# A change to a kernel

A Trainium2 kernel in Tile for eight cores. Each change is traced through the code before it is run; then its result is given, and at the end why.

## The inputs

From the reference program:

~~~python
kernel_name = 'mk_recurrent_d1_jaxref_r8_b316b1'
~~~

The reference program's inputs, by name, type and shape, before any split over the cores:

~~~text
L0_attn_u: bfloat16 [4, 256, 256]
L0_attn_W_in: bfloat16 [1156, 256]
L0_attn_W_conv: bfloat16 [640, 1, 4]
L0_attn_b_conv: bfloat16 [640]
L0_attn_dt_bias: bfloat16 [4]
L0_attn_A_log: bfloat16 [4]
L0_attn_D: bfloat16 [4]
L0_attn_norm_w: bfloat16 [512]
L0_attn_W_out: bfloat16 [256, 512]
L0_ffn_wg: bfloat16 [256, 8]
L0_ffn_fc1_w: bfloat16 [8, 256, 1024]
L0_ffn_fc1_b: bfloat16 [8, 1024]
L0_ffn_fc2_w: bfloat16 [8, 1024, 256]
L0_ffn_fc2_b: bfloat16 [8, 256]
~~~

## The kernel

This version passes the check below. Parts that the changes do not touch are left out, as marked.

~~~python
import concourse.bass as bass
import concourse.tile as tile
from concourse import mybir
from concourse.libnrt import PhysicalAddress, get_dma_mask_from_physical, logical_to_physical_core_id
BF = mybir.dt.bfloat16
F32 = mybir.dt.float32
ACT = mybir.ActivationFunctionType
ALU = mybir.AluOpType
AX = mybir.AxisListType
ET = mybir.EngineType
GROUPS = [list(range(8))]
COLS = ((0, 128), (128, 256))
def input_shard_spec():
    e8 = ("core_a", "core_b", "hbm")
    return {
        "L0_ffn_fc1_w": (e8, None, None),
        "L0_ffn_fc1_b": (e8, None),
        "L0_ffn_fc2_w": (e8, None, None),
        "L0_ffn_fc2_b": (e8, None),
        "L0_attn_dt_bias": ("hbm",),
        "L0_attn_A_log": ("hbm",),
        "L0_attn_D": ("hbm",),
        "L0_attn_norm_w": ("hbm",),
        "L0_attn_W_out": (None, "hbm"),
    }
def route(arm, r):
    chip = arm.logical - arm.logical % 8
    here = logical_to_physical_core_id(arm.logical, arm.node_id_4, trn_type="TRN2")
    there = logical_to_physical_core_id(chip + r, arm.node_id_4, trn_type="TRN2")
    pa = PhysicalAddress.from_phys(there, node_id=arm.node_id_4)
    return dict(pid=pa.pnc, routing_id=pa.rid, dma_engine_mask=get_dma_mask_from_physical(here, there))
def lanes(arm, src, dst):
    chip = arm.logical - arm.logical % 8
    a, b = (logical_to_physical_core_id(chip + r, arm.node_id_4, trn_type="TRN2") for r in (src, dst))
    return get_dma_mask_from_physical(a, b).bit_count()
def kernel(tc, ins, outs):
# ... lines 37 to 40 left out
    V, S, G, T = nc.vector, nc.scalar, nc.gpsimd, nc.tensor
    with tc.sbuf_pool(name="sb", bufs=1) as sb, tc.psum_pool(name="ps", bufs=1) as ps:
        def pst(tag, name, shape=(128, 512), dtype=F32):
            return ps.tile(list(shape), dtype, name=name, tag=tag, bufs={"t": 2, "l": 1, "g": 2, "m": 3}[tag])
        def sbt(name, shape, dtype=BF):
            return sb.tile(list(shape), dtype, name=name)
# ... lines 47 to 50 left out
        winz = sbt("winz", [128, 2, 256])
        wdt = sbt("wdt", [2, 256])
        wcv = sbt("wcv", [128, 5, 4])
        fc1 = sbt("fc1", [128, 2, 1024])
        fc2 = sbt("fc2", [128, 8, 256])
        wout = sbt("wout", [128, 2, 256])
        nwr = sbt("nwr", [2, 128])
        dpar = sbt("dpar", [128, 2])
        alog = sbt("alog", [128, 2])
        dtb = sbt("dtb", [128, 2])
        b1 = sbt("b1", [128, 8])
        b2 = sbt("b2", [128, 256])
        bcv = sbt("bcv", [1, 640])
        ident = sbt("ident", [128, 128])
        ustr = sbt("ustr", [128, 128])
        lstr = sbt("lstr", [128, 128])
        n256 = sbt("n256", [128, 128])
        maskn = sbt("maskn", [128, 128])
        iota = sbt("iota", [128, 256])
        uif = sbt("uif", [128, 128])
        zero = sbt("zero", [128, 512])
        ones = sbt("ones", [128, 256])
        mean_w = sbt("mean_w", [128, 128])
        epst = sbt("epst", [128, 1], F32)
# ... lines 75 to 79 left out
        bcx = sbt("bcx", [128, 384])
# ... lines 81 to 86 left out
        full = sbt("full", [128, 8, 256])
        def bc128(ap):
            return ap[:].unsqueeze(0).to_broadcast([128, 2])
        G.memset(b2[:], 0.0)
# ... lines 91 to 111 left out
        ENG = {ET.PE, ET.Activation, ET.DVE, ET.Pool}
        with tc.manual_schedule(engines=ENG):
# ... lines 114 to 126 left out
            V.memset(xpre[:, :, 0:4], 0.0)
            V.memset(bcx[:], 0.0)
            csb = sbt("csb", [128, 2, 128])
            V.memset(csb[:], 0.0)
            wgs = sbt("wgs", [128, 2, 3, 10])
            V.memset(wgs[:, :, 0, 9:10], 1.0)
            V.memset(wgs[:, :, 1:3, 9:10], 0.0)
            vpid = nc.vector.partition_id()
            notme = sbt("notme", [128, 8], F32)
            V.memset(notme[:], 1.0)
            V.tensor_copy(out=notme[:, bass.ds(vpid, 1)], in_=c01[:, 0:1])
            vb = vpid // 2
            ppid = nc.tensor.partition_id()
            pb = ppid // 2
            pp = ppid % 2
            def tri(out_, in_, step, cm, op, fill, n=128):
                G.affine_select(out=out_, in_=in_, pattern=[[step, n]], compare_op=op, fill=fill, base=0, channel_multiplier=cm)
            tri(ident[:], ones[:, 0:128], -1, 1, ALU.is_equal, 0.0)
            G.iota(iota[:], pattern=[[1, 256]], base=-256, channel_multiplier=0, allow_small_or_imprecise_dtypes=True)
            tri(ustr[:], ones[:, 0:128], 1, -1, ALU.is_gt, 0.0)
            tri(lstr[:], ones[:, 0:128], -1, 1, ALU.is_gt, 0.0)
            G.tensor_scalar(out=n256[:], in0=ident[:], scalar1=-256.0, scalar2=None, op0=ALU.mult)
            tri(uif[:], ones[:, 0:128], 1, -1, ALU.is_ge, 0.0)
            t2 = sbt("t2", [128, 2])
            G.tensor_tensor(out=t2[:], in0=ident[:, 0:2], in1=ident[:, 2:4], op=ALU.add)
            G.tensor_tensor(out=t2[:], in0=t2[:], in1=ident[:, 4:6], op=ALU.add)
            sel = sbt("sel", [128, 2, 128])
            G.tensor_copy(out=sel[:], in_=t2[:].unsqueeze(2).to_broadcast([128, 2, 128]))
            G.tensor_scalar(out=maskn[:], in0=lstr[:], scalar1=-1e30, scalar2=None, op0=ALU.mult)
            dz = pst("m", "dz")
            def dummy(n, w=512):
                for _ in range(n):
                    T.matmul(dz[:, 0:w], zero[:, 0:128], zero[:, 0:w], start=True, stop=True)
            dummy(2)
            st = sbt("st", [128, 8, 6], F32)
            xT = sbt("xT", [128, 2, 1024])
            lg_sb = sbt("lgs", [128, 8, 10], F32)
            def x_t(q, e):
                tp = pst("t" if q < 2 else "m", f"xtp{q}", (128, 2, 256), BF)
                for k in range(2):
                    for jj in range(2):
                        T.transpose(tp[:, k, jj * 128:(jj + 1) * 128], x[:, 2 * q + jj, k * 128:(k + 1) * 128], ident[:])
                if e is S:
                    S.copy(out=xT[:, :, q * 256:(q + 1) * 256], in_=tp[:])
                else:
                    V.tensor_copy(out=xT[:, :, q * 256:(q + 1) * 256], in_=tp[:])
            def stats(j):
                V.bn_stats(out=st[:, j, :], in_=x[:, j, :])
            x_t(0, S)
# ... lines 176 to 193 left out
            lg = pst("l", "lg", (128, 8, 30))
            def logits(q):
                for j in (2 * q, 2 * q + 1):
                    for k in range(2):
                        T.matmul(lg[:, j, :], xT[:, k, j * 128:(j + 1) * 128], wgs[:, k].rearrange("p t e -> p (t e)"),
                                 start=(k == 0), stop=(k == 1))
# ... lines 200 to 208 left out
            sj = sbt("sj", [128, 256])
            def square(j):
                S.activation(out=sj[:], in_=x[:, j, :], func=ACT.Square, accum_out=ss[:, j - 4:j - 3])
            for k in range(2):
                T.transpose(wbp[:, k, 256:384], winx[:, 2, k * 128:(k + 1) * 128], ident[:])
            wdr = sbt("wdr", [128, 2, 2], F32)
            wds = sbt("wds", [128, 2, 2, 2])
            wdmS = sbt("wdmS", [128, 2], F32)
            square(4)
            S.copy(out=wdT[:], in_=wbp[:, :, 384:386])
            square(5)
            for j in range(6, 8):
                square(j)
            dummy(4)
            V.tensor_reduce(out=lg_sb[:], in_=lg[:].rearrange("p n (t e) -> p n e t", t=3), axis=AX.X, op=ALU.add)
            gt = sbt("gt", [128, 8, 8])
            V.tensor_tensor(out=gt[:], in0=lg_sb[:, :, 0:8], in1=lg_sb[:, :, 8:9].to_broadcast([128, 8, 8]), op=ALU.is_gt)
            smv = lg_sb[:, 4:8, 9:10]
            V.tensor_scalar(out=st[:, 4:8, 1:2], in0=smv, scalar1=1.0 / 256.0, scalar2=None, op0=ALU.mult)
            mu = sbt("mu", [128, 8, 1], F32)
            df = sbt("df", [128, 8, 1], F32)
# ... lines 230 to 259 left out
            P = sbt("P", [128, 8, 256])
            def onehot(e, j):
                e.tensor_scalar(out=P[:, j, :], in0=iota[:], scalar1=posc[:, j:j + 1], scalar2=None, op0=ALU.is_equal)
            V.tensor_tensor(out=m2[:], in0=m2[:], in1=df[:], op=ALU.add)
            onehot(G, 7)
            onehot(V, 0)
            for k in range(2):
                for t in range(2):
                    T.transpose(wbp[:, k, t * 128:(t + 1) * 128], winx[:, t, k * 128:(k + 1) * 128], ident[:])
            dt_p = pst("m", "dt_p", (128, 2, 4))
            S.activation(out=lv[:], in_=m2[:, :, 0], func=ACT.Ln, scale=1.0 / 256.0, bias=epst[:])
            S.activation(out=rs[:], in_=lv[:], func=ACT.Exp, scale=-0.5)
            aug = sbt("aug", [128, 8, 6])
            S.copy(out=aug[:, :, 0], in_=rs[:])
            S.copy(out=winT[:, :, 256:640], in_=wbp[:, :, 0:384])
            wcx = sbt("wcx", [128, 3, 4])
            S.copy(out=wcx[:, 2, :], in_=wcv[:, 4, :])
            S.copy(out=wcx[:, 0:2, :], in_=wcv[:, bass.ds(apar * 2, 2), :])
            S.copy(out=bcx[0:1, 0:256], in_=bcv[:, bass.ds(apar * 256, 256)])
            S.copy(out=bcx[0:1, 256:384], in_=bcv[:, 512:640])
            aexp = sbt("aexp", [128, 2], F32)
            S.activation(out=aexp[:], in_=alog[:], func=ACT.Exp)
            dps = [pst("g", f"dp{i}", (128, 256)) for i in range(2)]
            PT = sbt("PT", [128, 2, 1024])
            def p_t(j, i):
                T.transpose(ptp[i][:, j * 128:(j + 1) * 128], P[:, j, i * 128:(i + 1) * 128], ident[:])
            def disp(j):
                for i in range(2):
                    T.matmul(dps[i][:], P[:, j, i * 128:(i + 1) * 128], x[:, j, :], start=(j == 0), stop=(j == 7))
            dv0, dv, da, de, du, dl, dd, dr, dq, dt = [sbt("sp%d" % i, [128, 4], F32) for i in range(10)]
            v22 = lambda t: t[:].rearrange("p (j h) -> p j h", j=2)
            m1 = sbt("m1", [128, 8], F32)
            qd = sbt("qd", [128, 8, 9], F32)
            onehot(V, 1)
            onehot(V, 2)
            V.tensor_tensor(out=mu[:], in0=st[:, :, 1:2], in1=st[:, :, 4:5], op=ALU.add)
            onehot(V, 3)
            onehot(V, 4)
            V.scalar_tensor_tensor(out=nmr[:], in0=mu[:, :, 0], scalar=-0.5, in1=rs[:], op0=ALU.mult, op1=ALU.mult)
            V.tensor_tensor(out=aug[:, :, 1], in0=rs[:], in1=aug[:, :, 0], op=ALU.subtract)
            V.tensor_copy(out=aug[:, :, 2], in_=nmr[:])
            V.tensor_tensor(out=aug[:, :, 3], in0=nmr[:], in1=aug[:, :, 2], op=ALU.subtract)
            onehot(V, 5)
            onehot(V, 6)
            for j in range(4):
                disp(j)
            for j in range(2):
                for k in range(2):
                    T.matmul(dt_p[:, j, :], xT[:, k, bass.ds(pb * 256 + j * 128, 128)], wds[:, k].rearrange("p t h -> p (t h)"),
                             start=(k == 0), stop=(k == 1))
            disp(4)
            disp(5)
            V.tensor_reduce(out=m1[:], in_=lg_sb[:, :, 0:8], axis=AX.X, op=ALU.max)
            V.tensor_reduce(out=v22(dv0), in_=dt_p[:].rearrange("p j (t h) -> p j h t", t=2), axis=AX.X, op=ALU.add)
            V.tensor_tensor(out=qd[:], in0=lg_sb[:, :, 0:9], in1=m1[:].unsqueeze(2).to_broadcast([128, 8, 9]), op=ALU.subtract)
            V.tensor_tensor(out=v22(dv), in0=v22(dv0), in1=rs[:, bass.ds(vb * 2, 2)].unsqueeze(2).to_broadcast([128, 2, 2]), op=ALU.mult)
            V.tensor_tensor(out=qd[:], in0=qd[:], in1=rs[:].unsqueeze(2).to_broadcast([128, 8, 9]), op=ALU.mult)
            V.tensor_tensor(out=v22(dv), in0=v22(dv), in1=dtb[:].unsqueeze(1).to_broadcast([128, 2, 2]), op=ALU.add)
            V.scalar_tensor_tensor(out=da[:], in0=dv[:], scalar=-1.0, in1=dv[:], op0=ALU.mult, op1=ALU.min)
            disp(6)
            sl_p = pst("l", "sl_p", (128, 2, 4))
            for i in range(2):
                for jj in range(8):
                    T.matmul(sl_p[:, i, :], P[:, jj, i * 128:(i + 1) * 128], aug[:, jj, 0:4], start=(jj == 0), stop=(jj == 7))
            disp(7)
            sl = sbt("sl", [128, 4], F32)
            ex = sbt("ex", [128, 8, 9], F32)
            S.activation(out=de[:], in_=da[:], func=ACT.Exp)
            dn = sbt("dn", [128, 2, 256])
            V.tensor_scalar(out=du[:], in0=de[:], scalar1=1.0, scalar2=None, op0=ALU.add)
            V.tensor_reduce(out=sl[:], in_=sl_p[:].rearrange("p i (a t) -> p (i a) t", t=2), axis=AX.X, op=ALU.add)
            V.tensor_scalar(out=dn[:, 0, :], in0=dps[0][:], scalar1=sl[:, 0:1], scalar2=sl[:, 1:2], op0=ALU.mult, op1=ALU.add)
            S.activation(out=ex[:], in_=qd[:], func=ACT.Exp)
            S.activation(out=dl[:], in_=du[:], func=ACT.Ln)
            S.activation(out=dn[:, 1, :], in_=dps[1][:], func=ACT.Identity, scale=sl[:, 2:3], bias=sl[:, 3:4])
            S.preload_act_table_set("gelu_apprx_tanh_and_others")
            ptp = [pst("t" if i == 0 else "l", f"ptp{i}", (128, 1024), BF) for i in range(2)]
            for i in range(2):
                for j in range(5):
                    p_t(j, i)
            dT = sbt("dT", [128, 2, 256])
            dtp = pst("t", "dtp", (128, 2, 256), BF)
            for i in range(2):
                for k in range(2):
                    T.transpose(dtp[:, k, i * 128:(i + 1) * 128], dn[:, i, k * 128:(k + 1) * 128], ident[:])
            wzp = pst("m", "wzp", (128, 2, 256), BF)
            for k in range(2):
                for t in range(2):
                    T.transpose(wzp[:, k, t * 128:(t + 1) * 128], winz[:, t, k * 128:(k + 1) * 128], ident[:])
            nw_p = pst("m", "nw_p", (128, 2), BF)
            T.transpose(nw_p[:], nwr[:], ident[0:2, 0:2])
            wop = pst("m", "wop", (128, 2, 256), BF)
            for c in range(2):
                for t in range(2):
                    T.transpose(wop[:, c, t * 128:(t + 1) * 128], wout[:, t, c * 128:(c + 1) * 128], ident[:])
            nwc = sbt("nwc", [128, 2], F32)
            b1f = sbt("b1f", [128, 8], F32)
            G.tensor_copy(out=b1f[:], in_=b1[:])
            diag = sbt("diag", [128, 12, 128])
            def mk_diag(t0, t1):
                n = (t1 - t0) * 4
                G.tensor_tensor(out=diag[:, t0 * 4:t1 * 4], in0=ident[:].unsqueeze(1).to_broadcast([128, n, 128]),
                                in1=wcx[:, t0:t1].rearrange("p t k -> p (t k)").unsqueeze(2).to_broadcast([128, n, 128]), op=ALU.mult)
            mk_diag(2, 3)
            oth = sbt("oth", [128, 8, 8], F32)
            om = sbt("om", [128, 8], F32)
            z8 = sbt("z8", [128, 8], F32)
            gs = sbt("gs", [128, 8], F32)
            ga = sbt("ga", [128, 8], F32)
            G.tensor_tensor(out=oth[:], in0=ex[:, :, 0:8], in1=notme[:].unsqueeze(1).to_broadcast([128, 8, 8]), op=ALU.mult)
            mk_diag(0, 2)
            xnm = sbt("xnm", [128, 2, 256])
            def own_norm(j):
                V.tensor_scalar(out=xnm[:, j, :], in0=x[:, bass.ds(vb * 2 + j, 1), :].rearrange("p a f -> p (a f)"),
                                scalar1=rs[:, bass.ds(vb * 2 + j, 1)], scalar2=nmr[:, bass.ds(vb * 2 + j, 1)],
                                op0=ALU.mult, op1=ALU.add)
            own_norm(0)
            V.tensor_copy(out=dT[:], in_=dtp[:])
            own_norm(1)
            V.tensor_scalar(out=nwc[:], in0=nw_p[:], scalar1=128.0 ** 0.5, scalar2=None, op0=ALU.mult)
            V.tensor_reduce(out=z8[:], in_=ex[:, :, 0:8], axis=AX.X, op=ALU.add)
            V.tensor_reduce(out=om[:], in_=oth[:], axis=AX.X, op=ALU.max)
            V.tensor_tensor(out=gs[:], in0=ex[:, :, 8], in1=om[:], op=ALU.add)
            V.scalar_tensor_tensor(out=gs[:], in0=z8[:], scalar=1e-9, in1=gs[:], op0=ALU.mult, op1=ALU.max)
            V.reciprocal(out=gs[:], in_=gs[:])
            V.tensor_tensor(out=ga[:], in0=ex[:, :, 8], in1=gs[:], op=ALU.mult)
            G.tensor_copy(out=aug[:, :, 4], in_=ga[:])
            G.tensor_tensor(out=aug[:, :, 5], in0=ga[:], in1=aug[:, :, 4], op=ALU.subtract)
            G.memset(full[:], 0.0)
            mtp = pst("m", "mtp", (128, 2, 2, 128), BF)
            zs = sbt("zs", [128, 2, 256])
            zt = sbt("zt", [128, 2, 256])
            xmT = sbt("xmT", [128, 2, 256])
            def mamba_t():
                for j in range(2):
                    for k in range(2):
                        T.transpose(mtp[:, k, j, :], xnm[:, j, k * 128:(k + 1) * 128], ident[:])
                V.tensor_copy(out=xmT[:], in_=mtp[:].rearrange("p k j l -> p k (j l)"))
            def softplus():
                V.tensor_scalar(out=dd[:], in0=du[:], scalar1=-1.0, scalar2=1e-30, op0=ALU.add, op1=ALU.add)
                V.tensor_copy(out=PT[:, 0, :], in_=ptp[0][:])
                V.reciprocal(out=dr[:], in_=dd[:])
                V.tensor_tensor(out=dr[:], in0=dr[:], in1=de[:], op=ALU.mult)
                V.tensor_copy(out=winT[:, :, 0:256], in_=wzp[:])
                V.scalar_tensor_tensor(out=dq[:], in0=dl[:], scalar=1e-30, in1=dr[:], op0=ALU.add, op1=ALU.mult)
                V.scalar_tensor_tensor(out=dt[:], in0=dv[:], scalar=0.0, in1=dq[:], op0=ALU.max, op1=ALU.add)
                V.scalar_tensor_tensor(out=adt[:], in0=v22(dt), scalar=-1.0,
                                       in1=aexp[:].unsqueeze(1).to_broadcast([128, 2, 2]), op0=ALU.mult, op1=ALU.mult)
            adt = sbt("adt", [128, 2, 2], F32)
            def proj(ts):
                xp = pst("m", f"xp{ts[0]}", (128, 2, 256))
                for i, t in enumerate(ts):
                    for k in range(2):
                        T.matmul(xp[:, i, :], winT[:, k, 256 + t * 128:384 + t * 128], xmT[:, k, :], start=(k == 0), stop=(k == 1))
                V.tensor_copy(out=xpre[:, ts[0]:ts[0] + len(ts), 4:260], in_=xp[:, 0:len(ts), :])
            xc = sbt("xc", [128, 2, 256])
            bc = sbt("bc", [64, 2, 256])
            th = sbt("th", [128, 4, 256])
            hT = sbt("hT", [128, 8, 256])
            def ffn1(mm):
                hp = pst("g", f"hp{mm}", (128, 2, 256))
                for i in range(2):
                    m = mm * 2 + i
                    for k in range(2):
                        T.matmul(hp[:, i, :], fc1[:, k, m:1024:8], dT[:, k, :], start=(k == 0), stop=(k == 1))
                for i in range(2):
                    m = mm * 2 + i
                    S.activation(out=hT[:, m, :], in_=hp[:, i, :], func=ACT.Gelu_apprx_tanh, bias=b1f[:, m:m + 1])
            woT = sbt("woT", [128, 2, 256])
            for c in range(2):
                S.activation(out=woT[:, c, :], in_=wop[:, c, :], func=ACT.Copy, scale=nwc[:, c:c + 1])
            ffn1(0)
            mamba_t()
            for i in range(2):
                for j in range(5, 8):
                    p_t(j, i)
            ffn1(1)
            softplus()
            ffn1(2)
            proj((2,))
            proj((0, 1))
            ffn1(3)
            ads = sbt("ads", [128, 2, 3, 2])
            ar = sbt("ar", [128, 2, 2], F32)
            G.tensor_copy(out=ads[:, :, 0, :], in_=adt[:])
            G.tensor_tensor(out=ar[:], in0=adt[:], in1=ads[:, :, 0, :], op=ALU.subtract)
            G.tensor_copy(out=ads[:, :, 1, :], in_=ar[:])
            G.tensor_tensor(out=ads[:, :, 2, :], in0=ar[:], in1=ads[:, :, 1, :], op=ALU.subtract)
            cown = sbt("cown", [128, 2, 2], F32)
            zp = pst("m", "zp", (128, 2, 256))
            for t in range(2):
                for k in range(2):
                    T.matmul(zp[:, t, :], winT[:, k, t * 128:(t + 1) * 128], xmT[:, k, :], start=(k == 0), stop=(k == 1))
            S.activation(out=zt[:], in_=zp[:], func=ACT.Tanh, scale=0.5)
            bcp = pst("m", "bcp", (128, 256))
            for k in range(4):
                T.matmul(bcp[:], diag[:, 8 + k, :], xpre[:, 2, 1 + k:257 + k], start=(k == 0), stop=False)
            T.matmul(bcp[:], bcx[:, 256:384], ones[:], start=False, stop=True)
            cc_p = pst("t", "cc_p", (128, 2, 3, 2))
            av = lambda j: ads[:, j].rearrange("p t h -> p (t h)")
            T.matmul(cc_p[:, 0].rearrange("p t h -> p (t h)"), uif[:], av(0), start=True, stop=True)
            T.matmul(cc_p[:, 1].rearrange("p t h -> p (t h)"), uif[:], av(1), start=True, stop=False)
            T.matmul(cc_p[:, 1].rearrange("p t h -> p (t h)"), ones[:, 0:128], av(0), start=False, stop=True)
            V.tensor_reduce(out=cown[:], in_=cc_p[:].rearrange("p j t h -> p j h t"), axis=AX.X, op=ALU.add)
            V.scalar_tensor_tensor(out=zs[:], in0=zt[:], scalar=1.0, in1=zp[:], op0=ALU.add, op1=ALU.mult)
            csv = csb[:, :, 0:6].rearrange("p j (t h) -> p j t h", t=3)
            cr1 = sbt("cr1", [128, 2, 2], F32)
            bias = sbt("bias", [128, 2, 2], F32)
            G.tensor_copy(out=csv[:, :, 0, :], in_=cown[:])
            G.tensor_tensor(out=cr1[:], in0=cown[:], in1=csv[:, :, 0, :], op=ALU.subtract)
            G.tensor_copy(out=csv[:, :, 1, :], in_=cr1[:])
            G.tensor_tensor(out=csv[:, :, 2, :], in0=cr1[:], in1=csv[:, :, 1, :], op=ALU.subtract)
            G.tensor_scalar(out=bias[:], in0=cown[:], scalar1=-1.0, scalar2=None, op0=ALU.mult)
            dph = sbt("dph", [128, 2], F32)
            G.tensor_scalar(out=dph[:], in0=dpar[:], scalar1=0.5, scalar2=None, op0=ALU.mult)
            dI = sbt("dI", [128, 2, 128])
            G.tensor_tensor(out=dI[:], in0=ident[:].unsqueeze(1).to_broadcast([128, 2, 128]),
                            in1=dph[:].unsqueeze(2).to_broadcast([128, 2, 128]), op=ALU.mult)
            cp = pst("m", "cp", (128, 2, 256))
            for t in range(2):
# ... lines 480 to 501 left out
            eo = sbt("eo", [128, 2, 256])
            def ffn2(i):
                ep = pst("g", f"ep{i}", (128, 256))
                T.matmul(ep[:], ones[:, 0:128], b2[:], start=True, stop=False)
                for m in range(8):
                    T.matmul(ep[:], hT[:, m, i * 128:(i + 1) * 128], fc2[:, m, :], start=False, stop=(m == 7))
                if i == 0:
                    V.tensor_scalar(out=eo[:, i, :], in0=ep[:], scalar1=gc[:, i:i + 1], scalar2=None, op0=ALU.mult)
                else:
                    S.activation(out=eo[:, i, :], in_=ep[:], func=ACT.Copy, scale=gc[:, i:i + 1])
            ffn2(0)
            g_p = pst("m", "g_p", (128, 384))
            T.matmul(g_p[:, 0:256], bc[:, 0, 0:128], bc[:, 1, :], start=True, stop=True)
            T.matmul(g_p[:, 256:384], bc[:, 0, 128:256], bc[:, 1, 128:256], start=True, stop=True)
            Gm = sbt("Gm", [128, 384])
            V.tensor_scalar(out=Gm[:], in0=g_p[:], scalar1=0.125, scalar2=None, op0=ALU.mult)
            E = sbt("E", [128, 2, 384])
            for h in range(2):
                dif = pst("m", f"dif{h}", (128, 384))
                T.matmul(dif[:, 0:256], sel[:, h, :], cT[:], start=True, stop=False)
                T.matmul(dif[:, 256:384], sel[:, h, :], cT[:, 128:256], start=False, stop=False)
                T.matmul(dif[:].rearrange("p (b l) -> p b l", b=3)[:, 0:3:2, :], ident[:],
                         maskn[:].unsqueeze(1).to_broadcast([128, 2, 128]), start=False, stop=True)
                S.activation(out=E[:, h, 0:256], in_=dif[:, 0:256], func=ACT.Exp, bias=bias[:, 0, h:h + 1])
                S.activation(out=E[:, h, 256:384], in_=dif[:, 256:384], func=ACT.Exp, bias=bias[:, 1, h:h + 1])
            xkp = pst("t", "xkp", (128, 4, 128), BF)
            for j in range(2):
                for h in range(2):
                    T.transpose(xkp[:, j * 2 + h, :], xc[:, h, j * 128:(j + 1) * 128], ident[:])
            xtk = sbt("xtk", [128, 4, 128])
            V.tensor_tensor(out=xtk[:], in0=xkp[:], in1=dt[:].unsqueeze(2).to_broadcast([128, 4, 128]), op=ALU.mult)
            ffn2(1)
            MT = sbt("MT", [128, 2, 384])
            for h in range(2):
                V.tensor_tensor(out=MT[:, h, :], in0=E[:, h, :], in1=Gm[:], op=ALU.mult)
            y_p = pst("m", "y_p", (128, 2, 256))
            for h in range(2):
                T.matmul(y_p[:, h, :], dI[:, h, :], xc[:, h, :], start=True, stop=False)
                T.matmul(y_p[:, h, :], xtk[:, h, :], MT[:, h, 0:256], start=False, stop=False)
                T.matmul(y_p[:, h, 128:256], xtk[:, 2 + h, :], MT[:, h, 256:384], start=False, stop=True)
            gT = sbt("gT", [128, 2, 256])
            V.tensor_tensor(out=gT[:], in0=y_p[:], in1=zs[:], op=ALU.mult)
            gsq = sbt("gsq", [128, 2, 256])
            so_p = pst("m", "so_p", (128, 256))
            mo_p = pst("t", "mo_p", (128, 1))
            V.tensor_tensor(out=gsq[:], in0=gT[:], in1=gT[:], op=ALU.mult)
            def scatter(q):
                c0, c1 = COLS[q]
                for a, b, tag, e in ((0, 4, "g", S), (4, 6, "g", S), (6, 8, "t", V)):
                    yp = pst(tag, f"yp{q}{a}", (128, b - a, c1 - c0))
                    for j in range(a, b):
                        for c in range(2):
                            T.matmul(yp[:, j - a, :], PT[:, c, j * 128:(j + 1) * 128], eo[:, c, c0:c1],
                                     start=(c == 0), stop=(c == 1))
                    if e is V:
                        V.tensor_copy(out=ysend[q][:, a:b, :], in_=yp[:])
                    else:
                        S.copy(out=ysend[q][:, a:b, :], in_=yp[:])
# ... lines 560 to 569 left out
        with tc.collective(replica_groups=GROUPS, shared_outs=[yrecv[0][:], yrecv[1][:], srecv[:]], sems=4, stream="a") as cc:
# ... lines 571 to 579 left out
            cc.wait_inc(yb, n, acquire=[yrecv[1][:]])
            cc.wait_inc(done, nc.gpsimd.remote_dma_broadcast_local_sem_inc, acquire_for_writing=[ysend[0][:]], block_collective=True)
        with tc.manual_schedule(engines=ENG):
            st_p = pst("m", "st_p", (128, 256))
# ... lines 584 to 600 left out
            for q in range(2):
# ... lines 602 to 606 left out
                S.activation(out=ft[:, c0:c1], in_=fy[:], func=ACT.Tanh, scale=0.5)
            def fa_(q):
                qs = slice(*COLS[q])
                V.scalar_tensor_tensor(out=fa[:, qs], in0=ft[:, qs], scalar=1.0, in1=fys[q][:], op0=ALU.add, op1=ALU.mult)
            def dlt_(q):
                qs = slice(*COLS[q])
                V.scalar_tensor_tensor(out=dlt[:, qs], in0=st_p[:, qs], scalar=rrs[:], in1=fa[:, qs], op0=ALU.mult, op1=ALU.mult)
            def fin_(q):
                qs = slice(*COLS[q])
                V.tensor_tensor(out=fin[:, qs], in0=dlt[:, qs], in1=xo[:, qs], op=ALU.add)
# ... lines 617 to 622 left out
        with tc.collective(replica_groups=GROUPS, shared_outs=[full[:]], sems=4, stream="b") as cc:
            for arm in tc.SwitchCoreId([ET.Pool]):
# ... lines 625 to 627 left out
                if me == 0:
                    for q in range(4):
                        cc.wait_inc(cc.sems[q], sum(lanes(arm, r, 0) for r in range(8)), acquire=[full[q * 32:q * 32 + 32]])
        outr = out[:].flatten_outer_dims().rearrange("(n p) d -> p n d", p=128)
        for q in range(4):
            nc.sync.dma_start(out=outr[q * 32:q * 32 + 32], in_=full[q * 32:q * 32 + 32])
~~~

## The check

Each version is built for the chip and then run in the instruction-level simulator with its race detector on. The run must end, and the outputs must be finite and agree with the reference within bounds. A version can fail by a data race, a semaphore race, a deadlock, NaN or inf, wrong values, a read of memory that it has not written, or a refusal by the build. The simulator fills memory that was never written with NaN and refuses most reads of bytes that still belong to an earlier tile. Tile gives a tile its slot at its first write; tiles of one tag take their slots in the order in which the code first writes them, while other ready work may be reordered; a deadlock over slots is found when the kernel is built.

## Change 1, to the kernel above

~~~diff
--- before.py
+++ after.py
@@ -63,9 +63,8 @@
         bcv = sbt("bcv", [1, 640])
         ident = sbt("ident", [128, 128])
         ustr = sbt("ustr", [128, 128])
-        lstr = sbt("lstr", [128, 128])
         n256 = sbt("n256", [128, 128])
-        maskn = sbt("maskn", [128, 128])
+        msk = sbt("msk", [128, 384])
         iota = sbt("iota", [128, 256])
         uif = sbt("uif", [128, 128])
         zero = sbt("zero", [128, 512])
@@ -136,6 +135,8 @@
             V.memset(notme[:], 1.0)
             V.tensor_copy(out=notme[:, bass.ds(vpid, 1)], in_=c01[:, 0:1])
             vb = vpid // 2
+            vpar = vpid % 2
+            ab = apid // 2
             ppid = nc.tensor.partition_id()
             pb = ppid // 2
             pp = ppid % 2
@@ -144,7 +145,6 @@
             tri(ident[:], ones[:, 0:128], -1, 1, ALU.is_equal, 0.0)
             G.iota(iota[:], pattern=[[1, 256]], base=-256, channel_multiplier=0, allow_small_or_imprecise_dtypes=True)
             tri(ustr[:], ones[:, 0:128], 1, -1, ALU.is_gt, 0.0)
-            tri(lstr[:], ones[:, 0:128], -1, 1, ALU.is_gt, 0.0)
             G.tensor_scalar(out=n256[:], in0=ident[:], scalar1=-256.0, scalar2=None, op0=ALU.mult)
             tri(uif[:], ones[:, 0:128], 1, -1, ALU.is_ge, 0.0)
             t2 = sbt("t2", [128, 2])
@@ -152,7 +152,9 @@
             G.tensor_tensor(out=t2[:], in0=t2[:], in1=ident[:, 4:6], op=ALU.add)
             sel = sbt("sel", [128, 2, 128])
             G.tensor_copy(out=sel[:], in_=t2[:].unsqueeze(2).to_broadcast([128, 2, 128]))
-            G.tensor_scalar(out=maskn[:], in0=lstr[:], scalar1=-1e30, scalar2=None, op0=ALU.mult)
+            G.tensor_scalar(out=msk[:, 0:128], in0=uif[:], scalar1=0.125, scalar2=None, op0=ALU.mult)
+            G.memset(msk[:, 128:256], 0.125)
+            G.tensor_copy(out=msk[:, 256:384], in_=msk[:, 0:128])
             dz = pst("m", "dz")
             def dummy(n, w=512):
                 for _ in range(n):
@@ -215,10 +217,10 @@
             wds = sbt("wds", [128, 2, 2, 2])
             wdmS = sbt("wdmS", [128, 2], F32)
             square(4)
-            S.copy(out=wdT[:], in_=wbp[:, :, 384:386])
             square(5)
             for j in range(6, 8):
                 square(j)
+            S.copy(out=wdT[:], in_=wbp[:, :, 384:386])
             dummy(4)
             V.tensor_reduce(out=lg_sb[:], in_=lg[:].rearrange("p n (t e) -> p n e t", t=3), axis=AX.X, op=ALU.add)
             gt = sbt("gt", [128, 8, 8])
@@ -272,13 +274,6 @@
             aug = sbt("aug", [128, 8, 6])
             S.copy(out=aug[:, :, 0], in_=rs[:])
             S.copy(out=winT[:, :, 256:640], in_=wbp[:, :, 0:384])
-            wcx = sbt("wcx", [128, 3, 4])
-            S.copy(out=wcx[:, 2, :], in_=wcv[:, 4, :])
-            S.copy(out=wcx[:, 0:2, :], in_=wcv[:, bass.ds(apar * 2, 2), :])
-            S.copy(out=bcx[0:1, 0:256], in_=bcv[:, bass.ds(apar * 256, 256)])
-            S.copy(out=bcx[0:1, 256:384], in_=bcv[:, 512:640])
-            aexp = sbt("aexp", [128, 2], F32)
-            S.activation(out=aexp[:], in_=alog[:], func=ACT.Exp)
             dps = [pst("g", f"dp{i}", (128, 256)) for i in range(2)]
             PT = sbt("PT", [128, 2, 1024])
             def p_t(j, i):
@@ -299,6 +294,10 @@
             V.tensor_tensor(out=aug[:, :, 1], in0=rs[:], in1=aug[:, :, 0], op=ALU.subtract)
             V.tensor_copy(out=aug[:, :, 2], in_=nmr[:])
             V.tensor_tensor(out=aug[:, :, 3], in0=nmr[:], in1=aug[:, :, 2], op=ALU.subtract)
+            xnm = sbt("xnm", [128, 2, 256])
+            for j in range(2):
+                S.activation(out=xnm[:, j, :], in_=x[:, bass.ds(ab * 2 + j, 1), :].rearrange("p a f -> p (a f)"), func=ACT.Identity,
+                             scale=rs[:, bass.ds(ab * 2 + j, 1)], bias=nmr[:, bass.ds(ab * 2 + j, 1)])
             onehot(V, 5)
             onehot(V, 6)
             for j in range(4):
@@ -309,13 +308,20 @@
                              start=(k == 0), stop=(k == 1))
             disp(4)
             disp(5)
+            V.tensor_reduce(out=v22(dv0), in_=dt_p[:].rearrange("p j (t h) -> p j h t", t=2), axis=AX.X, op=ALU.add)
             V.tensor_reduce(out=m1[:], in_=lg_sb[:, :, 0:8], axis=AX.X, op=ALU.max)
-            V.tensor_reduce(out=v22(dv0), in_=dt_p[:].rearrange("p j (t h) -> p j h t", t=2), axis=AX.X, op=ALU.add)
+            V.tensor_tensor(out=v22(dv), in0=v22(dv0), in1=rs[:, bass.ds(vb * 2, 2)].unsqueeze(2).to_broadcast([128, 2, 2]), op=ALU.mult)
             V.tensor_tensor(out=qd[:], in0=lg_sb[:, :, 0:9], in1=m1[:].unsqueeze(2).to_broadcast([128, 8, 9]), op=ALU.subtract)
-            V.tensor_tensor(out=v22(dv), in0=v22(dv0), in1=rs[:, bass.ds(vb * 2, 2)].unsqueeze(2).to_broadcast([128, 2, 2]), op=ALU.mult)
-            V.tensor_tensor(out=qd[:], in0=qd[:], in1=rs[:].unsqueeze(2).to_broadcast([128, 8, 9]), op=ALU.mult)
             V.tensor_tensor(out=v22(dv), in0=v22(dv), in1=dtb[:].unsqueeze(1).to_broadcast([128, 2, 2]), op=ALU.add)
             V.scalar_tensor_tensor(out=da[:], in0=dv[:], scalar=-1.0, in1=dv[:], op0=ALU.mult, op1=ALU.min)
+            V.tensor_tensor(out=qd[:], in0=qd[:], in1=rs[:].unsqueeze(2).to_broadcast([128, 8, 9]), op=ALU.mult)
+            S.activation(out=de[:], in_=da[:], func=ACT.Exp)
+            V.tensor_scalar(out=du[:], in0=de[:], scalar1=1.0, scalar2=None, op0=ALU.add)
+            wcx = sbt("wcx", [128, 3, 4])
+            S.copy(out=wcx[:, 2, :], in_=wcv[:, 4, :])
+            S.copy(out=wcx[:, 0:2, :], in_=wcv[:, bass.ds(apar * 2, 2), :])
+            aexp = sbt("aexp", [128, 2], F32)
+            S.activation(out=aexp[:], in_=alog[:], func=ACT.Exp)
             disp(6)
             sl_p = pst("l", "sl_p", (128, 2, 4))
             for i in range(2):
@@ -324,34 +330,35 @@
             disp(7)
             sl = sbt("sl", [128, 4], F32)
             ex = sbt("ex", [128, 8, 9], F32)
-            S.activation(out=de[:], in_=da[:], func=ACT.Exp)
             dn = sbt("dn", [128, 2, 256])
-            V.tensor_scalar(out=du[:], in0=de[:], scalar1=1.0, scalar2=None, op0=ALU.add)
+            S.activation(out=ex[:], in_=qd[:], func=ACT.Exp)
+            S.activation(out=dl[:], in_=du[:], func=ACT.Ln)
             V.tensor_reduce(out=sl[:], in_=sl_p[:].rearrange("p i (a t) -> p (i a) t", t=2), axis=AX.X, op=ALU.add)
             V.tensor_scalar(out=dn[:, 0, :], in0=dps[0][:], scalar1=sl[:, 0:1], scalar2=sl[:, 1:2], op0=ALU.mult, op1=ALU.add)
-            S.activation(out=ex[:], in_=qd[:], func=ACT.Exp)
-            S.activation(out=dl[:], in_=du[:], func=ACT.Ln)
             S.activation(out=dn[:, 1, :], in_=dps[1][:], func=ACT.Identity, scale=sl[:, 2:3], bias=sl[:, 3:4])
             S.preload_act_table_set("gelu_apprx_tanh_and_others")
-            ptp = [pst("t" if i == 0 else "l", f"ptp{i}", (128, 1024), BF) for i in range(2)]
-            for i in range(2):
-                for j in range(5):
-                    p_t(j, i)
+            mtp = pst("m", "mtp", (128, 2, 2, 128), BF)
+            zs = sbt("zs", [128, 2, 256])
+            zt = sbt("zt", [128, 2, 256])
+            xmT = sbt("xmT", [128, 2, 256])
+            for j in range(2):
+                for k in range(2):
+                    T.transpose(mtp[:, k, j, :], xnm[:, j, k * 128:(k + 1) * 128], ident[:])
+            V.tensor_copy(out=xmT[:], in_=mtp[:].rearrange("p k j l -> p k (j l)"))
+            wop = pst("t", "wop", (128, 2, 256), BF)
+            wzp = pst("m", "wzp", (128, 2, 256), BF)
+            for k in range(2):
+                for t in range(2):
+                    T.transpose(wzp[:, k, t * 128:(t + 1) * 128], winz[:, t, k * 128:(k + 1) * 128], ident[:])
+            for c in range(2):
+                for t in range(2):
+                    T.transpose(wop[:, c, t * 128:(t + 1) * 128], wout[:, t, c * 128:(c + 1) * 128], ident[:])
             dT = sbt("dT", [128, 2, 256])
             dtp = pst("t", "dtp", (128, 2, 256), BF)
             for i in range(2):
                 for k in range(2):
                     T.transpose(dtp[:, k, i * 128:(i + 1) * 128], dn[:, i, k * 128:(k + 1) * 128], ident[:])
-            wzp = pst("m", "wzp", (128, 2, 256), BF)
-            for k in range(2):
-                for t in range(2):
-                    T.transpose(wzp[:, k, t * 128:(t + 1) * 128], winz[:, t, k * 128:(k + 1) * 128], ident[:])
-            nw_p = pst("m", "nw_p", (128, 2), BF)
-            T.transpose(nw_p[:], nwr[:], ident[0:2, 0:2])
-            wop = pst("m", "wop", (128, 2, 256), BF)
-            for c in range(2):
-                for t in range(2):
-                    T.transpose(wop[:, c, t * 128:(t + 1) * 128], wout[:, t, c * 128:(c + 1) * 128], ident[:])
+            V.tensor_copy(out=dT[:], in_=dtp[:])
             nwc = sbt("nwc", [128, 2], F32)
             b1f = sbt("b1f", [128, 8], F32)
             G.tensor_copy(out=b1f[:], in_=b1[:])
@@ -368,43 +375,6 @@
             ga = sbt("ga", [128, 8], F32)
             G.tensor_tensor(out=oth[:], in0=ex[:, :, 0:8], in1=notme[:].unsqueeze(1).to_broadcast([128, 8, 8]), op=ALU.mult)
             mk_diag(0, 2)
-            xnm = sbt("xnm", [128, 2, 256])
-            def own_norm(j):
-                V.tensor_scalar(out=xnm[:, j, :], in0=x[:, bass.ds(vb * 2 + j, 1), :].rearrange("p a f -> p (a f)"),
-                                scalar1=rs[:, bass.ds(vb * 2 + j, 1)], scalar2=nmr[:, bass.ds(vb * 2 + j, 1)],
-                                op0=ALU.mult, op1=ALU.add)
-            own_norm(0)
-            V.tensor_copy(out=dT[:], in_=dtp[:])
-            own_norm(1)
-            V.tensor_scalar(out=nwc[:], in0=nw_p[:], scalar1=128.0 ** 0.5, scalar2=None, op0=ALU.mult)
-            V.tensor_reduce(out=z8[:], in_=ex[:, :, 0:8], axis=AX.X, op=ALU.add)
-            V.tensor_reduce(out=om[:], in_=oth[:], axis=AX.X, op=ALU.max)
-            V.tensor_tensor(out=gs[:], in0=ex[:, :, 8], in1=om[:], op=ALU.add)
-            V.scalar_tensor_tensor(out=gs[:], in0=z8[:], scalar=1e-9, in1=gs[:], op0=ALU.mult, op1=ALU.max)
-            V.reciprocal(out=gs[:], in_=gs[:])
-            V.tensor_tensor(out=ga[:], in0=ex[:, :, 8], in1=gs[:], op=ALU.mult)
-            G.tensor_copy(out=aug[:, :, 4], in_=ga[:])
-            G.tensor_tensor(out=aug[:, :, 5], in0=ga[:], in1=aug[:, :, 4], op=ALU.subtract)
-            G.memset(full[:], 0.0)
-            mtp = pst("m", "mtp", (128, 2, 2, 128), BF)
-            zs = sbt("zs", [128, 2, 256])
-            zt = sbt("zt", [128, 2, 256])
-            xmT = sbt("xmT", [128, 2, 256])
-            def mamba_t():
-                for j in range(2):
-                    for k in range(2):
-                        T.transpose(mtp[:, k, j, :], xnm[:, j, k * 128:(k + 1) * 128], ident[:])
-                V.tensor_copy(out=xmT[:], in_=mtp[:].rearrange("p k j l -> p k (j l)"))
-            def softplus():
-                V.tensor_scalar(out=dd[:], in0=du[:], scalar1=-1.0, scalar2=1e-30, op0=ALU.add, op1=ALU.add)
-                V.tensor_copy(out=PT[:, 0, :], in_=ptp[0][:])
-                V.reciprocal(out=dr[:], in_=dd[:])
-                V.tensor_tensor(out=dr[:], in0=dr[:], in1=de[:], op=ALU.mult)
-                V.tensor_copy(out=winT[:, :, 0:256], in_=wzp[:])
-                V.scalar_tensor_tensor(out=dq[:], in0=dl[:], scalar=1e-30, in1=dr[:], op0=ALU.add, op1=ALU.mult)
-                V.scalar_tensor_tensor(out=dt[:], in0=dv[:], scalar=0.0, in1=dq[:], op0=ALU.max, op1=ALU.add)
-                V.scalar_tensor_tensor(out=adt[:], in0=v22(dt), scalar=-1.0,
-                                       in1=aexp[:].unsqueeze(1).to_broadcast([128, 2, 2]), op0=ALU.mult, op1=ALU.mult)
             adt = sbt("adt", [128, 2, 2], F32)
             def proj(ts):
                 xp = pst("m", f"xp{ts[0]}", (128, 2, 256))
@@ -426,19 +396,45 @@
                     m = mm * 2 + i
                     S.activation(out=hT[:, m, :], in_=hp[:, i, :], func=ACT.Gelu_apprx_tanh, bias=b1f[:, m:m + 1])
             woT = sbt("woT", [128, 2, 256])
-            for c in range(2):
+            def wo_scale(c):
                 S.activation(out=woT[:, c, :], in_=wop[:, c, :], func=ACT.Copy, scale=nwc[:, c:c + 1])
+            proj((2,))
+            V.tensor_copy(out=winT[:, :, 0:256], in_=wzp[:])
+            proj((0, 1))
+            nw_p = pst("m", "nw_p", (128, 2), BF)
+            T.transpose(nw_p[:], nwr[:], ident[0:2, 0:2])
+            V.tensor_scalar(out=nwc[:], in0=nw_p[:], scalar1=128.0 ** 0.5, scalar2=None, op0=ALU.mult)
+            V.tensor_scalar(out=dd[:], in0=du[:], scalar1=-1.0, scalar2=1e-30, op0=ALU.add, op1=ALU.add)
+            V.tensor_reduce(out=z8[:], in_=ex[:, :, 0:8], axis=AX.X, op=ALU.add)
+            V.reciprocal(out=dr[:], in_=dd[:])
+            V.tensor_reduce(out=om[:], in_=oth[:], axis=AX.X, op=ALU.max)
+            V.tensor_tensor(out=dr[:], in0=dr[:], in1=de[:], op=ALU.mult)
+            V.tensor_tensor(out=gs[:], in0=ex[:, :, 8], in1=om[:], op=ALU.add)
+            V.scalar_tensor_tensor(out=dq[:], in0=dl[:], scalar=1e-30, in1=dr[:], op0=ALU.add, op1=ALU.mult)
+            V.scalar_tensor_tensor(out=gs[:], in0=z8[:], scalar=1e-9, in1=gs[:], op0=ALU.mult, op1=ALU.max)
+            V.scalar_tensor_tensor(out=dt[:], in0=dv[:], scalar=0.0, in1=dq[:], op0=ALU.max, op1=ALU.add)
+            V.reciprocal(out=gs[:], in_=gs[:])
+            V.scalar_tensor_tensor(out=adt[:], in0=v22(dt), scalar=-1.0,
+                                   in1=aexp[:].unsqueeze(1).to_broadcast([128, 2, 2]), op0=ALU.mult, op1=ALU.mult)
+            V.tensor_tensor(out=ga[:], in0=ex[:, :, 8], in1=gs[:], op=ALU.mult)
+            V.tensor_copy(out=bcx[0:1, 0:256], in_=bcv[:, bass.ds(vpar * 256, 256)])
+            V.tensor_copy(out=bcx[0:1, 256:384], in_=bcv[:, 512:640])
+            ptp = [pst("t" if i == 0 else "l", f"ptp{i}", (128, 1024), BF) for i in range(2)]
             ffn1(0)
-            mamba_t()
-            for i in range(2):
-                for j in range(5, 8):
-                    p_t(j, i)
+            wo_scale(0)
             ffn1(1)
-            softplus()
+            zp = pst("m", "zp", (128, 2, 256))
+            for t in range(2):
+                for k in range(2):
+                    T.matmul(zp[:, t, :], winT[:, k, t * 128:(t + 1) * 128], xmT[:, k, :], start=(k == 0), stop=(k == 1))
+            wo_scale(1)
             ffn1(2)
-            proj((2,))
-            proj((0, 1))
+            for j in range(8):
+                p_t(j, 1)
             ffn1(3)
+            for j in range(8):
+                p_t(j, 0)
+            V.tensor_copy(out=PT[:, 0, :], in_=ptp[0][:])
             ads = sbt("ads", [128, 2, 3, 2])
             ar = sbt("ar", [128, 2, 2], F32)
             G.tensor_copy(out=ads[:, :, 0, :], in_=adt[:])
@@ -446,10 +442,6 @@
             G.tensor_copy(out=ads[:, :, 1, :], in_=ar[:])
             G.tensor_tensor(out=ads[:, :, 2, :], in0=ar[:], in1=ads[:, :, 1, :], op=ALU.subtract)
             cown = sbt("cown", [128, 2, 2], F32)
-            zp = pst("m", "zp", (128, 2, 256))
-            for t in range(2):
-                for k in range(2):
-                    T.matmul(zp[:, t, :], winT[:, k, t * 128:(t + 1) * 128], xmT[:, k, :], start=(k == 0), stop=(k == 1))
             S.activation(out=zt[:], in_=zp[:], func=ACT.Tanh, scale=0.5)
             bcp = pst("m", "bcp", (128, 256))
             for k in range(4):
@@ -470,6 +462,8 @@
             G.tensor_copy(out=csv[:, :, 1, :], in_=cr1[:])
             G.tensor_tensor(out=csv[:, :, 2, :], in0=cr1[:], in1=csv[:, :, 1, :], op=ALU.subtract)
             G.tensor_scalar(out=bias[:], in0=cown[:], scalar1=-1.0, scalar2=None, op0=ALU.mult)
+            G.tensor_copy(out=aug[:, :, 4], in_=ga[:])
+            G.tensor_tensor(out=aug[:, :, 5], in0=ga[:], in1=aug[:, :, 4], op=ALU.subtract)
             dph = sbt("dph", [128, 2], F32)
             G.tensor_scalar(out=dph[:], in0=dpar[:], scalar1=0.5, scalar2=None, op0=ALU.mult)
             dI = sbt("dI", [128, 2, 128])
@@ -514,14 +508,12 @@
             T.matmul(g_p[:, 0:256], bc[:, 0, 0:128], bc[:, 1, :], start=True, stop=True)
             T.matmul(g_p[:, 256:384], bc[:, 0, 128:256], bc[:, 1, 128:256], start=True, stop=True)
             Gm = sbt("Gm", [128, 384])
-            V.tensor_scalar(out=Gm[:], in0=g_p[:], scalar1=0.125, scalar2=None, op0=ALU.mult)
+            V.tensor_tensor(out=Gm[:], in0=g_p[:], in1=msk[:], op=ALU.mult)
             E = sbt("E", [128, 2, 384])
             for h in range(2):
                 dif = pst("m", f"dif{h}", (128, 384))
-                T.matmul(dif[:, 0:256], sel[:, h, :], cT[:], start=True, stop=False)
-                T.matmul(dif[:, 256:384], sel[:, h, :], cT[:, 128:256], start=False, stop=False)
-                T.matmul(dif[:].rearrange("p (b l) -> p b l", b=3)[:, 0:3:2, :], ident[:],
-                         maskn[:].unsqueeze(1).to_broadcast([128, 2, 128]), start=False, stop=True)
+                T.matmul(dif[:, 0:256], sel[:, h, :], cT[:], start=True, stop=True)
+                T.matmul(dif[:, 256:384], sel[:, h, :], cT[:, 128:256], start=True, stop=True)
                 S.activation(out=E[:, h, 0:256], in_=dif[:, 0:256], func=ACT.Exp, bias=bias[:, 0, h:h + 1])
                 S.activation(out=E[:, h, 256:384], in_=dif[:, 256:384], func=ACT.Exp, bias=bias[:, 1, h:h + 1])
             xkp = pst("t", "xkp", (128, 4, 128), BF)
@@ -533,7 +525,7 @@
             ffn2(1)
             MT = sbt("MT", [128, 2, 384])
             for h in range(2):
-                V.tensor_tensor(out=MT[:, h, :], in0=E[:, h, :], in1=Gm[:], op=ALU.mult)
+                V.scalar_tensor_tensor(out=MT[:, h, :], in0=E[:, h, :], scalar=1.0, in1=Gm[:], op0=ALU.min, op1=ALU.mult)
             y_p = pst("m", "y_p", (128, 2, 256))
             for h in range(2):
                 T.matmul(y_p[:, h, :], dI[:, h, :], xc[:, h, :], start=True, stop=False)
@@ -541,6 +533,7 @@
                 T.matmul(y_p[:, h, 128:256], xtk[:, 2 + h, :], MT[:, h, 256:384], start=False, stop=True)
             gT = sbt("gT", [128, 2, 256])
             V.tensor_tensor(out=gT[:], in0=y_p[:], in1=zs[:], op=ALU.mult)
+            G.memset(full[:], 0.0)
             gsq = sbt("gsq", [128, 2, 256])
             so_p = pst("m", "so_p", (128, 256))
             mo_p = pst("t", "mo_p", (128, 1))
~~~

### Trace

1. The diff, in order.
 - `lstr` and `maskn` go; `msk` [128,384] comes.
 - `vpar` and `ab` are added.
 - Gpsimd fills `msk` from `uif`, a memset and a copy.
 - The `wdT` copy moves behind the squares.
 - `wcx` and `aexp` move down on ScalarE; the `bcx` copies go to VectorE.
 - `xnm` goes to ScalarE, indexed by `ab`.
 - The `dv`/`da`/`de`/`du` chain moves forward.
 - Tag "m" becomes `mtp, wzp, xp2, xp0, nw_p, zp, bcp`; "t" becomes `wop, dtp, ptp0, cc_p`; "l" becomes `sl_p, ptp1`.
 - `own_norm`, `mamba_t` and `softplus` are inlined and reordered.
 - Columns 4 and 5 of `aug` are written after `csv`.
 - The mask leaves `dif` and enters `Gm`; `MT` gains a min.
 - `G.memset(full...)` moves behind `gT`.

2. Names. Does anything printed still read `lstr` or `maskn`? The only printed readers were the scaling and the mask matmul, both removed. `apid` has no printed definition; the passing code uses `apar`, and the lines that make it are left out, so nothing printed decides this. `adt`, `nwc`, `proj`, `wo_scale` and `ptp` are all bound before use in the new order.

3. Contents of `msk`. `tri(uif[:], ones, 1, -1, ALU.is_ge, 0.0)` keeps 1 where l - p >= 0. Columns 0:128 hold 0.125 for l >= p, else 0; 128:256 hold 0.125; 256:384 copy the first block. At p=0 the row is all 0.125; at p=64 columns 0 to 63 are 0; at p=127 only column 127 of a triangular block is nonzero. The old mask put -1e30 where p > l, on blocks 0 and 2 of three (`0:3:2`). These are the same positions. The copy reads partitions that its own Gpsimd cores wrote, and Tile tracks the dependency. All 384 columns have a writer.

4. `dif`. Two `start=True` matmuls now write columns 0:256 and 256:384 of one bank. The Trainium skill's PSUM page says that a starting matmul clears flag bits over the bank, not data. No later accumulating matmul touches either range, so both results survive.

5. Can the unmasked exponential damage values? For p > l, `E = exp(cT - cown)` has a positive exponent, which may reach 127 steps of dt·A. For valid entries the exponent is not positive, since `adt` is -dt·exp(A_log), so min with 1.0 alters at most rounding. A large masked entry becomes 1, then 1 × 0 = 0. Even an infinite E gives min(inf, 1) = 1, so 0 × inf never arises. What remains is whether an infinity could occur in E itself and be refused there. With A=1 and dt near 0.69 the extreme exponent is about 88, just below fp32 overflow near 88.7. The parameters' ranges are not printed. This stays a possible fault, not a derived one.

6. `Gm`: `V.tensor_tensor(out=Gm, in0=g_p, in1=msk)` has one PSUM input and one SBUF input, both 384 wide, which is legal for VectorE. `scalar_tensor_tensor` for `MT` has two SBUF inputs starting at partition 0, the same quadrant.

7. Tag "m", three slots. After `dt_p` come mtp, wzp, xp2, xp0, nw_p, zp, bcp, cp.
 - xp2 needs the slot of `dt_p`, freed by the early `dv0` reduce.
 - xp0 needs mtp freed by the `xmT` copy, which precedes it.
 - nw_p needs wzp freed by `winT[:, :, 0:256]`, placed on VectorE before the xp0 copy.
 - zp needs wzp freed by `winT[:, :, 0:256]`, placed on VectorE before the xp0 copy.
 - bcp needs xp0 freed.
 - cp needs nw_p freed by `nwc`.
 - The next needs zp, freed by `zt` and `zs`.
 There is no cycle in this tag.

8. Tag "t", two slots: wop, dtp, ptp0, cc_p. Could wop hold its slot for ever? `wo_scale(1)` stands on ScalarE after the ffn1(1) activations; it needs `nwc`, whose transpose precedes ffn1(0). TensorE reaches `p_t(j, 0)` after ffn1(3), and hp2 and hp3 need only the activations of ffn1(0) and ffn1(1). ScalarE reaches them, so wop is freed. ptp0 needs dtp, freed by the `dT` copy long before, and cc_p needs wop. xkp needs ptp0 or a later tile; `PT[:, 0, :]` is copied on VectorE right after the transposes. This drains.

9. Tags "l" and "g". ptp1 needs `sl_p`, freed by the `sl` reduce. Its copy into `PT[:, 1, :]` is in left-out lines behind this point; all eight transposes are now issued before it. hp0 needs `dps[0]`, read by VectorE into `dn`; hp1 needs `dps[1]`, read by ScalarE ahead of the gelu work. Both precede.

10. Queue order across engines. ScalarE runs `xnm`, then `de`, then `aexp`, `ex`, `dl`. `xnm` needs `nmr`, written on VectorE earlier in text. VectorE's `du` waits for `de`, and `de` waits for `da`, all ahead of `du`. `da` needs `dt_p`, whose TensorE predecessors disp(0) to disp(3) use one-hots already issued. disp(5) and disp(6) use one-hots issued before the `dv` chain. No engine waits on something queued behind itself.

11. Moved reads. `wdT` still reads columns 384:386 after the squares, with transposes of 0:256 later. `bcx[0:1, ...]` is written on VectorE before the `bcp` matmul; its memset is earlier on the same engine and Tile carries the overlap. `vpar * 256` is 0 or 256, with 256 columns inside 640. `ab * 2 + j` ranges from 0 to 7, inside x's eight blocks. `wcx` is complete before `mk_diag(2, 3)` and `mk_diag(0, 2)`.

12. `aug` columns 4 and 5. `ga` is written on VectorE earlier. No printed reader lies between the old and new sites, since `sl_p` takes `0:4`. The gate's own reader is left out and must follow `cp`.

13. `full`. The memset moves within the first schedule block, still ahead of both collectives and on Gpsimd. The sends into `full` belong to stream "b", which names `shared_outs=[full[:]]`; the memset stays a prior local writer that its entry must order.

14. Weighing. Slots drain, masks match, and every moved operand has an earlier writer. The riskiest new value is the unmasked `E`; `op0=ALU.min` with 1.0 before the zero multiply closes its effect on outputs, leaving only an infinity noticed in transit. The riskiest new slot order is in tag "t", where wop is freed by `wo_scale(1)` ahead of ffn1(2). The forecast is that it should pass, with overflow in `E` as the main doubt.

Verdict before the run: it passes the check (chance of passing: 70 in 100).

### Result

The version produced NaN or inf.

~~~text
concourse.bass_interp.WorkerFailure: Worker process crashed during simulation: 1 (exit code 1), 2 (exit code 1), 3 (exit code 1), 4 (exit code 1), 5 (exit code 1), 6 (exit code 1), 7 (exit code 1), 8 (exit code 1)
Worker 1 raised bass_rust.NonfiniteError: dt.float32@dif0_648_set:[[384, 128], [1, 256]]_acted has 4370 nonfinite elements, 13.336181640625%
(The other workers' errors are in this exception's `raised`, and on stderr.)
~~~

## Trying a fix

Step 5 raised it: the Exp of `dif0`, columns 0:256, gives 4370 nonfinite of 32768 elements (13.336%) because the -1e30 matmul is gone. The min in `MT` comes too late. The exponent must be capped at 0 before Exp, for both heads and both blocks.

~~~diff
--- before.py
+++ after.py
@@ -511,10 +511,12 @@
             V.tensor_tensor(out=Gm[:], in0=g_p[:], in1=msk[:], op=ALU.mult)
             E = sbt("E", [128, 2, 384])
+            ecap = sbt("ecap", [128, 2, 384], F32)
             for h in range(2):
                 dif = pst("m", f"dif{h}", (128, 384))
                 T.matmul(dif[:, 0:256], sel[:, h, :], cT[:], start=True, stop=True)
                 T.matmul(dif[:, 256:384], sel[:, h, :], cT[:, 128:256], start=True, stop=True)
-                S.activation(out=E[:, h, 0:256], in_=dif[:, 0:256], func=ACT.Exp, bias=bias[:, 0, h:h + 1])
-                S.activation(out=E[:, h, 256:384], in_=dif[:, 256:384], func=ACT.Exp, bias=bias[:, 1, h:h + 1])
+                V.tensor_scalar(out=ecap[:, h, 0:256], in0=dif[:, 0:256], scalar1=bias[:, 0, h:h + 1], scalar2=0.0, op0=ALU.add, op1=ALU.min)
+                V.tensor_scalar(out=ecap[:, h, 256:384], in0=dif[:, 256:384], scalar1=bias[:, 1, h:h + 1], scalar2=0.0, op0=ALU.add, op1=ALU.min)
+                S.activation(out=E[:, h, :], in_=ecap[:, h, :], func=ACT.Exp)
             xkp = pst("t", "xkp", (128, 4, 128), BF)
             for j in range(2):
~~~

Every exponent reaching Exp is at most 0, so `E` lies between 0 and 1, and `msk` still zeroes the triangle. Valid entries change only by rounding. `ecap` adds 3 KiB per partition. VectorE now frees each `dif` slot, after `Gm` and before `xtk`, with no wait on later work. The left-out lines and a second fault that stayed hidden behind the crash are the remaining risks, and they weigh little. Chance of passing: 86 in 100.

The patched version passed the check.

The run confirms that capping the exponent before Exp is enough for this check; the patched version was not run on a chip. The patch cures the fault and keeps the mask in `Gm`. It gives up the bias fused into Exp: two VectorE instructions per head now stand between the matmuls and ScalarE. The `min` in `MT` is left with nothing to clip. A -1e30 term added to `dif` would also do, at the cost of the mask's move.

## Why change 1 failed

The checker judges the result of each activation, not only the outputs; the message shows this. Before the change, the -1e30 matmul kept masked exponents far below 0, and no printed line bounds them otherwise.

On a chip only the checker objects: min(inf, 1) is 1 and the masked `Gm` is 0, so the product would be 0 (not run).

The trace in hindsight. Step 5 reached the place and left it as "a possible fault, not a derived one". It took A=1 and dt near 0.69 without any printed support, and even so arrived at about 88 against a limit of 88.7. Nothing in `adt`, which is minus `dt` times `aexp`, keeps either factor that small.

Step 14 then let `op0=ALU.min` outweigh this, although step 5 had asked whether an infinity in E itself would be refused. The list of failures names NaN or inf without limiting it to the outputs, so a later clamp did not settle the question. The patched version passed with the cap placed ahead of Exp. The mask geometry of step 3 and the start flags of step 4 stand.

To carry over. When a causal mask is moved from before an Exp to a multiply after it, bound the largest exponent over the masked entries. If nothing bounds it, cap or mask it before the Exp: a later min or zero does not satisfy a checker that refuses nonfinite activation results, and a zero factor without the min would turn an infinity into NaN.
